# Splitting the expert-pair combine by lower and higher expert so half of it loads early, with reworked routing weights and Pool index-column copies

A Trainium2 kernel in raw Bass, reviewed for correctness before it was run.

## The reference

~~~python
import numpy as np
import jax
import jax.numpy as jnp
def _softmax(x, axis=-1):
    return jax.nn.softmax(x, axis=axis)
def _gelu(x):
    return jax.nn.gelu(x, approximate=True)
def _silu(x):
    return jax.nn.silu(x)
def _sigmoid(x):
    return jax.nn.sigmoid(x)
def _layernorm(x, axis=-1, eps=1e-05):
    m = jnp.mean(x, axis=axis, keepdims=True)
    v = jnp.var(x, axis=axis, keepdims=True)
    return (x - m) / jnp.sqrt(v + eps)
def _scatter_add(tgt, idx, src, axis=0):
    return tgt.at[idx].add(src)
def _segment_sum(src, seg, n):
    return jax.ops.segment_sum(src, seg, n)
kernel_name = 'mk_gnn_ffn_d1_gnn_r32_bd2e38'
def setup_inputs(seed: int=0):
    np.random.seed(seed)
    _w = jnp.asarray
    def _rec_inputs():
        import jax
        import jax.numpy as jnp
        _gk = jax.random.key(seed)
        x = -0.0002117 + 1 * jax.random.normal(jax.random.fold_in(_gk, 1), (3125, 256), jnp.float32)
        _s = jax.random.randint(jax.random.fold_in(_gk, 2), (25000,), 0, 3125, jnp.int32)
        _d = jax.random.randint(jax.random.fold_in(_gk, 3), (25000,), 0, 3125, jnp.int32)
        _loop = jnp.arange(3125, dtype=jnp.int32)
        src = jnp.concatenate([_s, _d, _loop])
        dst = jnp.concatenate([_d, _s, _loop])
        _o = jnp.argsort(dst, stable=True)
        src = src[_o]
        dst = dst[_o]
        return (x, src, dst)
    x, src, dst = _rec_inputs()
    def _L0_gnn_setup():
        import jax, jax.numpy as jnp
        import numpy as np
        N_NODES = 3125
        N_EDGES = 100000
        D = 256
        key = jax.random.key(seed)
        ks = jax.random.split(key, 6)
        x = jax.random.normal(ks[0], (N_NODES, D), dtype=jnp.float32)
        edge_src = jax.random.randint(ks[1], (N_EDGES,), 0, N_NODES, dtype=jnp.int32)
        edge_dst = jax.random.randint(ks[2], (N_EDGES,), 0, N_NODES, dtype=jnp.int32)
        w = jnp.ones((1,), dtype=jnp.float32) * 3.0
        W1 = jax.random.normal(ks[3], (64, D), dtype=jnp.float32) * 0.05
        W2 = jax.random.normal(ks[4], (32, 64), dtype=jnp.float32) * 0.1
        W3 = jax.random.normal(ks[5], (D, 32), dtype=jnp.float32) * 0.1
        return {'x': x, 'edge_src': edge_src, 'edge_dst': edge_dst, 'w': w, 'W1': W1, 'W2': W2, 'W3': W3}
    _L0_gnn_all = _L0_gnn_setup()
    _L0_gnn_in = {k: v for k, v in _L0_gnn_all.items() if k in ('w', 'W1', 'W2', 'W3')}
    del _L0_gnn_all
    def _L0_ffn_setup():
        import jax, jax.numpy as jnp
        import numpy as np
        E = 8
        K = 2
        D = 256
        H = 512
        DOUT = 256
        EPS = 1e-05
        key = jax.random.key(seed)
        ks = jax.random.split(key, 9)
        s = 0.02
        return {'x': jax.random.normal(ks[0], (4, 256, D), jnp.float32), 'gamma': 1.0 + 0.05 * jax.random.normal(ks[1], (D,), jnp.float32), 'beta': 0.05 * jax.random.normal(ks[2], (D,), jnp.float32), 'Wr': 0.01 * jax.random.normal(ks[3], (D, E), jnp.float32), 'br': jnp.zeros((E,), jnp.float32), 'W1': s * jax.random.normal(ks[4], (E, D, H), jnp.float32), 'b1': s * jax.random.normal(ks[5], (E, H), jnp.float32), 'W2': s * jax.random.normal(ks[6], (E, H, DOUT), jnp.float32), 'b2': s * jax.random.normal(ks[7], (E, DOUT), jnp.float32)}
    _L0_ffn_all = _L0_ffn_setup()
    _L0_ffn_in = {k: v for k, v in _L0_ffn_all.items() if k in ('gamma', 'beta', 'Wr', 'br', 'W1', 'b1', 'W2', 'b2')}
    del _L0_ffn_all
    return {'x': x, 'src': src, 'dst': dst, 'L0_gnn_w': _L0_gnn_in['w'], 'L0_gnn_W1': _L0_gnn_in['W1'], 'L0_gnn_W2': _L0_gnn_in['W2'], 'L0_gnn_W3': _L0_gnn_in['W3'], 'L0_ffn_gamma': _L0_ffn_in['gamma'], 'L0_ffn_beta': _L0_ffn_in['beta'], 'L0_ffn_Wr': _L0_ffn_in['Wr'], 'L0_ffn_br': _L0_ffn_in['br'], 'L0_ffn_W1': _L0_ffn_in['W1'], 'L0_ffn_b1': _L0_ffn_in['b1'], 'L0_ffn_W2': _L0_ffn_in['W2'], 'L0_ffn_b2': _L0_ffn_in['b2']}
def reference(x, src, dst, L0_gnn_w, L0_gnn_W1, L0_gnn_W2, L0_gnn_W3, L0_ffn_gamma, L0_ffn_beta, L0_ffn_Wr, L0_ffn_br, L0_ffn_W1, L0_ffn_b1, L0_ffn_W2, L0_ffn_b2):
    import jax
    import jax.numpy as jnp
    def _L0_gnn_ref(x, edge_src, edge_dst, w, W1, W2, W3):
        import jax, jax.numpy as jnp
        import numpy as np
        N_NODES = 3125
        N_EDGES = 100000
        D = 256
        agg = jax.ops.segment_sum(x[edge_dst], edge_src, num_segments=N_NODES)
        y = agg + w * x
        h = jax.nn.relu(jnp.einsum('nd,hd->nh', y, W1))
        h = jax.nn.relu(jnp.einsum('nh,gh->ng', h, W2))
        h = jax.nn.relu(jnp.einsum('ng,og->no', h, W3))
        return h + x
    def _L0_ffn_ref(x, gamma, beta, Wr, br, W1, b1, W2, b2):
        import jax, jax.numpy as jnp
        import numpy as np
        E = 8
        K = 2
        D = 256
        H = 512
        DOUT = 256
        EPS = 1e-05
        mu = jnp.mean(x, axis=-1, keepdims=True)
        var = jnp.mean(jnp.square(x - mu), axis=-1, keepdims=True)
        xn = (x - mu) * jax.lax.rsqrt(var + EPS) * gamma + beta
        logits = jnp.einsum('bsd,de->bse', xn, Wr) + br
        top_vals, top_idx = jax.lax.top_k(logits, K)
        w = jax.nn.softmax(top_vals, axis=-1)
        w_full = jnp.einsum('bsk,bske->bse', w, jax.nn.one_hot(top_idx, E, dtype=w.dtype))
        y = jnp.zeros(x.shape[:-1] + (DOUT,), x.dtype)
        for e in range(E):
            h = jax.nn.gelu(jnp.einsum('bsd,dh->bsh', xn, W1[e]) + b1[e], approximate=False)
            y_e = jnp.einsum('bsh,hd->bsd', h, W2[e]) + b2[e]
            y = y + y_e * w_full[..., e, None]
        return y
    x = x + _L0_gnn_ref(_layernorm(x, axis=-1), src, dst, L0_gnn_w, L0_gnn_W1, L0_gnn_W2, L0_gnn_W3)
    x = x + _L0_ffn_ref(_layernorm(x, axis=-1)[None], L0_ffn_gamma, L0_ffn_beta, L0_ffn_Wr, L0_ffn_br, L0_ffn_W1, L0_ffn_b1, L0_ffn_W2, L0_ffn_b2)[0]
    return x
_drawn_inputs = setup_inputs
def setup_inputs(seed=0):
    import zlib
    import numpy as np
    out = dict(_drawn_inputs(seed))
    spreads = {'L0_ffn_br': (0.0, 0.312)}
    factors = {'L0_ffn_gamma': 8.0,
     'L0_ffn_beta': 8.0,
     'L0_ffn_Wr': 3.117,
     'L0_ffn_b1': 22.076,
     'L0_ffn_b2': 8.0}
    for name, (base, spread) in spreads.items():
        noise = np.random.default_rng([zlib.crc32(name.encode()), seed]).standard_normal(out[name].shape)
        drawn = base * np.exp(spread * noise) if base else spread * noise
        out[name] = jnp.asarray(drawn.astype(out[name].dtype))
    for name, factor in factors.items():
        out[name] = (out[name] * factor).astype(out[name].dtype)
    return out
~~~

## The kernel before

This version passed the check below.

Parts that the change does not touch are left out, as marked.

~~~python
from contextlib import ExitStack
import concourse.bass as bass
from concourse import mybir
from concourse.alu_op_type import AluOpType as ALU
F32 = mybir.dt.float32
BF16 = mybir.dt.bfloat16
I32 = mybir.dt.int32
ACT = mybir.ActivationFunctionType
AX = mybir.AxisListType
P = 128
N = 3125
E = 53125
D = 256
T = 125
NT = N // T
G = 5
NG = NT // G
F1, F2 = 64, 32
EC = E // T
WD = 5
NQ = T // WD
NW = NT * NQ
CH = P
WC = WD * NT
WB = 4
NC = -(-NQ // WB)
MAX_ROUNDS = -(-E // CH)
NX = 8
H = 512
KD, KH = D // P, H // P
NB = (2 * N + NX * (P - 1)) // P
MIN_QUADS = -(-(-(-2 * N // P)) // 4)
MAX_QUADS = NB // 4
EPS = 1e-5
MAGIC = 12582912.0
BIG = 3.0e38
def build(nc, x, src, dst, gnn_w, gW1, gW2, gW3, gamma, beta, Wr, br, W1, b1, W2, b2, out):
    ctx = ExitStack()
    with ctx:
        def sb(name, shape, dt, where=ctx):
            return where.enter_context(nc.sbuf_tensor(name, shape, dt))
        def sem(name):
            return ctx.enter_context(nc.semaphore(name))
        def ds(start, size):
            return bass.DynSlice(start, size)
        key_dram = nc.dram_tensor("edge_key", [E], F32, kind="Internal").ap()
        kl_dram = nc.dram_tensor("edge_key_lo", [E + CH, 2], F32, kind="Internal").ap()
        tok_dram = nc.dram_tensor("token_rows", [N, D], F32, kind="Internal").ap()
        pair_dram = nc.dram_tensor("pair_rows", [2 * N + NB * P, D], F32, kind="Internal").ap()
        res = sb("res", [T, NT, D], F32)
        z = sb("z", [T, NT, F1], F32)
        w1_sb = sb("w1_sb", [P, NX, KD, H], F32)
        w2_sb = sb("w2_sb", [P, NX, KH, D], F32)
        ident = sb("ident", [P, P], F32)
        ident16 = sb("ident16", [P, P], BF16)
# ... lines 56 to 67 left out
        gW2T = sb("gW2T", [F1, F2], F32)
        gW3T = sb("gW3T", [P, D], F32)
        h2T = sb("h2T", [P, G, T], F32)
        wr_sb = sb("wr_sb", [P, KD, NX], F32)
        w_sb = sb("w_sb", [P, 1], F32)
        tile1 = sb("tile1", [T, NT], F32)
        ex_m8 = sb("ex_m8", [T, NT, NX], F32)
        logit = sb("logit", [T, NT, NX], F32)
        wgt = sb("wgt", [T, NT, 2], F32)
        thr = sb("thr", [T, NG], F32)
        rounds_f = sb("rounds_f", [1, 4], F32)
        rounds_i = sb("rounds_i", [1, 1], I32)
        psum = ctx.enter_context(nc.psum_tensor("psum", [P, 8, 512], F32))
        acc = psum[:, 0:4, :].rearrange("p b c -> p (b c)")
        L = {n: sem("load_" + n) for n in ("edges", "nextrow", "small", "few", "bcast", "experts")}
        x_in = [sem(f"load_x{g}") for g in range(NG)]
        c_pool, c_dve, c_pe = sem("const_pool"), sem("const_dve"), sem("const_pe")
        c_act, c_more = sem("const_act"), sem("const_more")
        link_dve, link_round, link_late = sem("link_dve"), sem("link_round"), sem("link_late")
# ... lines 87 to 102 left out
        tok_pool, tok_dve = sem("tok_ready_pool"), sem("tok_ready_dve")
        tok_stored, tokT_psum, tokT_sb = sem("tok_stored"), sem("tokT_psum"), sem("tokT_sb")
        logitT_psum, logitT_sb = sem("logitT_psum"), sem("logitT_sb")
        logit_psum, logit_sb = sem("logit_psum"), sem("logit_sb")
        r_dve, r_pe, r_act = sem("r_dve"), sem("r_pe"), sem("r_act")
        pair_oh, pair_mm = sem("pair_oh"), sem("pair_mm")
        slots_ready, gcol_ready, scol_ready = sem("slots_ready"), sem("gcol_ready"), sem("scol_ready")
        xg_in = [sem(f"xg_in{i}") for i in range(4)]
        xgT_psum, xgT_sb, up_psum, up_sb = sem("xgT_psum"), sem("xgT_sb"), sem("up_psum"), sem("up_sb")
        w1_copied, gelu_sb = sem("w1_copied"), sem("gelu_sb")
        down_psum, down_sb = sem("down_psum"), sem("down_sb")
        scattered = [sem(f"scattered{i}") for i in range(4)]
        fin_in = [sem(f"fin_in{g}") for g in range(NG)]
        fin_half, fin_done, out_stored = sem("fin_half"), sem("fin_done"), sem("out_stored")
        early = ExitStack()
        start_f = sb("start_f", [T, NG + 1], F32, early)
        start_i = sb("start_i", [T, NG], I32, early)
        gath = sb("gath", [T, NG, CH, 2], F32, early)
        keyT = sb("keyT", [P, 2, NW], BF16, early)
        xn = sb("xn", [T, 2, G, D], F32, early)
        stats = sb("stats", [T, NT, 6], F32, early)
        mv = sb("mv", [T, NT, 2], F32, early)
# ... lines 125 to 133 left out
        prep = ExitStack()
        edge_i = sb("edge_i", [T, 2, EC], I32, prep)
        next_i = sb("next_i", [T, 1], I32, prep)
        edge_f = sb("edge_f", [T, 2, EC], F32, prep)
        next_f = sb("next_f", [T, 1], F32, prep)
# ... lines 139 to 157 left out
        b2_sb = sb("b2_sb", [P, NX, D], F32, lt)
        gidx = sb("gidx", [P, NB], I32, lt)
        sidx = sb("sidx", [P, NB], I32, lt)
        ebi = sb("ebi", [1, NB], I32, lt)
        quads_i = sb("quads_i", [1, 1], I32, lt)
        tok = sb("tok", [T, NT, D], F32, lt)
        mlp = ExitStack()
        y1 = sb("y1", [T, NT, F1], F32, mlp)
# ... lines 166 to 171 left out
        std_2 = sb("std_2", [T, NT], F32, mlp)
        rstd2 = sb("rstd2", [T, NT], F32, mlp)
        tokT = sb("tokT", [P, KD, G, T], F32, mlp)
        logitT = sb("logitT", [NX, G, T], F32, mlp)
        mlp.close()
        route = ExitStack()
        rt = [sb(f"rt{i}", [T, NT, NX], F32, route) for i in range(4)]
        mask = sb("mask", [T, 2, NT, NX], F32, route)
        sel = sb("sel", [T, NT, NX], BF16, route)
        top = sb("top", [T, 4, NT], F32, route)
        tot = sb("tot", [P, NX, NT], F32, route)
        blk = sb("blk", [P, 4, NX], F32, route)
        pos = sb("pos", [T, 2, NT], F32, route)
        pblk = sb("pblk", [T, 2, NT], F32, route)
        pblk16 = sb("pblk16", [T, 2, NT], BF16, route)
        plane16 = sb("plane16", [T, 2, NT], BF16, route)
        tile16 = sb("tile16", [T, NT], BF16, route)
        pairno16 = sb("pairno16", [T, 2, NT], BF16, route)
        oh_lane = sb("oh_lane", [T, 2, P, NT], BF16, route)
        oh_blk = sb("oh_blk", [T, 2, NB, NT], BF16, route)
        oh_val = sb("oh_val", [T, 2, 2, NB, NT], BF16, route)
        slot = sb("slot", [P, 6, NB], F32, route)
        pair_no = sb("pair_no", [T, 2], F32, route)
        spare_row = sb("spare_row", [P, 1], F32, route)
        quads_f = sb("quads_f", [1, 1], F32, route)
        ebt = sb("ebt", [1, NB, NX], F32, route)
        ebf = sb("ebf", [1, NB], F32, route)
        route.close()
        gcol = sb("gcol", [P, 4], I32, lt)
        scol = sb("scol", [P, 4], I32, lt)
        xg = sb("xg", [P, 4, D], F32, lt)
        xgT = sb("xgT", [P, 2, KD, P], F32, lt)
        w1_now = sb("w1_now", [P, 2, KD, H], F32, lt)
        up = sb("up", [P, 2, KH, P], F32, lt)
# ... lines 206 to 208 left out
        def chain(eng, s):
# ... lines 210 to 215 left out
            def start(base):
                st["base"], st["n"] = base, 0
            return done, settle, start, st
        def spread(eng, to, from_, s):
            for p0, p1 in ((0, 112), (112, T)):
                eng.dma_start(to[p0:p1], from_[p0:p1]).then_inc(s, 16)
        AT_DVE = (0, 2, 4)
        AT_ACT = (1, 3)
        LAG = 4
        H3 = (6, 7, 0)
        TURN = (1, 2)
        AFFINE_POOL = 3
        halves = ((0, 3), (3, 5))
        SET = 5
        def at_count(r, kt, g):
            mine = AT_DVE if g in AT_DVE else AT_ACT
            return (at_dve if g in AT_DVE else at_act), (r * NT + kt) * len(mine) + mine.index(g) + 2
        def tok_ready(g):
            return (tok_pool, g + 1) if g < AFFINE_POOL else (tok_dve, g + 1 - AFFINE_POOL)
        def fin(g):
            n = G * 2 * D
            flat = (w1_sb if g < 3 else w2_sb)[0:T].rearrange("p e k h -> p (e k h)")
            return flat[:, (g % 3) * n:(g % 3 + 1) * n].rearrange("p (t d) -> p t d", t=G)
        x_t = x.rearrange("(t p) d -> p t d", p=T)
        out_t = out.rearrange("(t p) d -> p t d", p=T)
        tok_t = tok_dram.rearrange("(t p) d -> p t d", p=T)
        pair_t = pair_dram[0:2 * N, :].rearrange("(t p k) d -> p t k d", p=T, k=2)
        block = ctx.enter_context(nc.Block())
        def tiles_in_pairs(eng, body):
            with eng.Fori(0, (NT - 1) // 2) as i:
                body(2 * i + 1, 1)
                body(2 * i + 2, 0)
        def middle_quads(eng):
            return eng.value_load(quads_i[0:1, 0:1], min_val=MIN_QUADS - 3, max_val=MAX_QUADS - 3)
        def all_blocks(eng, middle, body):
            for b in range(8):
                body(b, b % 4, b // 4, False)
            with eng.Fori(2, middle + 2) as i:
                for j in range(4):
                    body(4 * i + j, j, i, False)
            for j in range(4):
                body(4 * (middle + 2) + j, j, middle + 2, True)
        def static(b):
            return isinstance(b, int)
        @block.sync
        def _(sp):
# ... lines 262 to 269 left out
            for g in range(NG):
                spread(sp, res[:, g * G:(g + 1) * G, :], x_t[:, g * G:(g + 1) * G, :], x_in[g])
            sp.dma_start(wr_sb[:], Wr.rearrange("(a p) e -> p a e", p=P)).then_inc(L["few"], 16)
            sp.dma_start(w_sb[:], gnn_w.rearrange("(a b) -> a b", a=1).broadcast_to([P, 1])).then_inc(L["few"], 16)
# ... lines 274 to 279 left out
            sp.wait_ge(got_key, 16 * NG)
            sp.dma_start(w1_sb[:].rearrange("p e k h -> p (e k) h"),
                         W1.rearrange("e (k p) h -> p (e k) h", p=P)).then_inc(L["experts"], 16)
            sp.dma_start(w2_sb[:].rearrange("p e k h -> p (e k) h"),
                         W2.rearrange("e (k p) h -> p (e k) h", p=P)).then_inc(L["experts"], 16)
            sp.wait_ge(res_ready, NG)
            sp.wait_ge(y_ready, 1)
            sp.dma_start(gam[:], gamma.rearrange("(a d) -> a d", a=1).broadcast_to([T, D])).then_inc(L["bcast"], 16)
            sp.dma_start(bet[:], beta.rearrange("(a d) -> a d", a=1).broadcast_to([T, D])).then_inc(L["bcast"], 16)
            sp.dma_start(br_sb[:], br.rearrange("(a d) -> a d", a=1).broadcast_to([T, NX])).then_inc(L["bcast"], 16)
            sp.dma_start(b2_sb[:], b2.rearrange("(a e) h -> a e h", a=1).broadcast_to([P, NX, D])).then_inc(L["experts"], 16)
            for g in range(NG):
                sp.wait_ge(*tok_ready(g))
                spread(sp, tok_t[:, g * G:(g + 1) * G, :], tok[:, g * G:(g + 1) * G, :], tok_stored)
            sp.wait_ge(slots_ready, 1)
            middle = middle_quads(sp)
            for i in range(4):
                sp.wait_ge(scattered[i], 16 * (middle + 3))
            for g in range(NG):
                spread(sp, fin(g), pair_t[:, g * G:(g + 1) * G, :, :].rearrange("p t k d -> p t (k d)"), fin_in[g])
        @block.gpsimd
        def _(pool):
            pool.iota(iota[:], pattern=[[1, P]], base=0, channel_multiplier=0,
                      allow_small_or_imprecise_dtypes=True).then_inc(c_pool, 1)
            pool.iota(part[:], pattern=[[0, 1]], base=0, channel_multiplier=1,
                      allow_small_or_imprecise_dtypes=True).then_inc(c_pool, 1)
            pool.memset(ones[:], 1.0).then_inc(c_pool, 1)
            pool.memset(eps[:], EPS).then_inc(c_pool, 1)
            pool.memset(eps2[:], EPS * EPS).then_inc(c_pool, 1)
# ... lines 309 to 324 left out
            for g in range(NG):
                pool.indirect_dma_start(out=rows[:, g, :], out_offset=None,
                                        in_=key_dram.rearrange("(r c) -> r c", c=EC),
                                        in_offset=bass.IndirectOffsetOnAxis(ap=row_i[:, g:g + 1], axis=0)
                                        ).then_inc(row_got, 16)
            def gather_edges():
                for g in range(NG):
                    pool.indirect_dma_start(out=gath[:, g, :, :].rearrange("p c k -> p (c k)"), out_offset=None,
                                            in_=kl_dram,
                                            in_offset=bass.IndirectOffsetOnAxis(ap=start_i[:, g:g + 1], axis=0)
                                            ).then_inc(got_key, 16)
            def add_normalised(g):
                grp = slice(g * G, (g + 1) * G)
                pool.wait_ge(xn_ready, (g + 1) * G)
                pool.tensor_tensor(res[:, grp, :], res[:, grp, :], xn[:, g % 2, :, :], ALU.add).then_inc(res_ready, 1)
            add_normalised(0)
            pool.wait_ge(idx_ready, 1)
# ... lines 342 to 345 left out
            pool.wait_ge(rounds_ready, 1)
            n_rounds = pool.value_load(rounds_i[0:1, 0:1], min_val=1, max_val=MAX_ROUNDS)
            with pool.Fori(0, n_rounds) as r:
                pool.wait_ge(idx_ready, r + 2)
                pool.wait_ge(keyT_psum, (r + 1) * 4)
                pool.nop(nofuse=True)
                gather_edges()
            pool.wait_ge(L["bcast"], 48)
            done, settle, start, st = chain(pool, link_affine)
            for g in range(AFFINE_POOL):
                t_ = tok[:, g * G:(g + 1) * G, :]
                pool.wait_ge(tok_norm, g + 1)
                done(pool.tensor_tensor(t_, t_, gam[:].unsqueeze(1).broadcast_to([T, G, D]), ALU.mult))
                settle()
                pool.tensor_tensor(t_, t_, bet[:].unsqueeze(1).broadcast_to([T, G, D]), ALU.add).then_inc(tok_pool, 1)
            def gather_block(b, j):
                pool.tensor_copy(gcol[:, j:j + 1], gidx[:, ds(b, 1)]).then_inc(gcol_ready, 1)
                pool.wait_ge(gcol_ready, b + 1)
                pool.nop(nofuse=True)
                pool.indirect_dma_start(out=xg[:, j, :], out_offset=None, in_=tok_dram,
                                        in_offset=bass.IndirectOffsetOnAxis(ap=gcol[:, j:j + 1], axis=0)
                                        ).then_inc(xg_in[j], 16)
            def gather_ahead(b, j):
                pool.wait_ge(xgT_psum, b + 1)
                gather_block(b + 4, j)
            def scatter_block(b, j):
                pool.wait_ge(down_sb, b + 1)
                pool.tensor_copy(scol[:, j:j + 1], sidx[:, ds(b, 1)]).then_inc(scol_ready, 1)
                pool.wait_ge(scol_ready, b + 1)
                pool.nop(nofuse=True)
                pool.indirect_dma_start(out=pair_dram, out_offset=bass.IndirectOffsetOnAxis(ap=scol[:, j:j + 1], axis=0),
                                        in_=yb[:, j, :], in_offset=None).then_inc(scattered[j], 16)
            def block(b, j, i, last):
                if not last:
                    gather_ahead(b, j)
                if not (static(b) and b < 2):
                    scatter_block(b - 2, (j - 2) % 4)
            pool.wait_ge(slots_ready, 1)
            pool.wait_ge(tok_stored, 32 * NG)
            for j in range(4):
                gather_block(j, j)
            middle = middle_quads(pool)
            all_blocks(pool, middle, block)
            for j in (2, 3):
                scatter_block(4 * (middle + 2) + j, j)
            for j in range(4):
                pool.wait_ge(scattered[j], 16 * (middle + 3))
        @block.scalar
        def _(act):
            act.wait_ge(c_pe, 1)
            act.copy(gW1T[:].rearrange("p k f -> p (k f)"), psum[:, 7, 0:2 * F1]).then_inc(c_act, 1)
            act.copy(gW2T[:], psum[0:F1, 7, 2 * F1:2 * F1 + F2]).then_inc(c_act, 1)
            act.wait_ge(c_more, 2)
            act.copy(gW3T[0:F2, :], psum[0:F2, 7, 160:160 + D]).then_inc(c_act, 1)
# ... lines 400 to 483 left out
            act.wait_ge(r_dve, 1)
            act.activation(top[:, 3, :], top[:, 3, :], ACT.Exp).then_inc(r_act, 1)
            act.wait_ge(L["experts"], 48)
            act.wait_ge(slots_ready, 1)
            def copy_w1(b, j):
# ... lines 489 to 491 left out
                act.copy(w1_now[:, j % 2, :, :].rearrange("p k h -> p (k h)"),
                         w1_sb[:, ds(e, 1), :, :].rearrange("p a k h -> p (a k h)")).then_inc(w1_copied, 1)
            copy_w1(0, 0)
            def block(b, j, i, last):
# ... lines 496 to 503 left out
            for g in range(NG):
                act.wait_ge(fin_done, g + 1)
                spread(act, out_t[:, g * G:(g + 1) * G, :], res[:, g * G:(g + 1) * G, :], out_stored)
            act.wait_ge(out_stored, 32 * NG)
        @block.tensor
        def _(pe):
# ... lines 510 to 558 left out
            with pe.Fori(0, n_rounds) as r:
# ... lines 560 to 577 left out
                def turn(kt, par, g, early):
                    if g == 0:
                        pe.wait_ge(win_sb, r * NT * NC + (kt + 1) * NC)
                    if not (early and g < 2):
                        pe.wait_ge(*at_count(r, kt if g >= 2 else kt - 1, (g - 2) % G))
                    bank = psum[0:T, 6 + (par + g) % 2, :].bitcast(BF16)
                    for h in range(G):
# ... lines 585 to 625 left out
            def third_layer(g):
                for i in range(len(H3)):
                    if g >= 1:
                        pe.wait_ge(h3_used, (g - 1) * len(H3) + i + 1)
                    for t in range(2 * i, min(2 * i + 2, G)):
                        pe.wait_ge(h2_sb, g * 2 + (1 if t < 3 else 2))
                        c = (t % 2) * D
                        last = pe.matmul(psum[0:T, H3[i], c:c + D], h2T[:, t, :], gW3T[:], start=True, stop=True)
# ... lines 634 to 683 left out
            def turn_x(b, j, i):
# ... lines 685 to 687 left out
                for k in range(KD):
                    last = pe.transpose(psum[:, 6 + j % 2, k * P:(k + 1) * P], xg[:, j, k * P:(k + 1) * P], ident[:])
                last.then_inc(xgT_psum, 1)
            def up_mm(b, j):
                pe.wait_ge(w1_copied, b + 1)
# ... lines 693 to 721 left out
        def _(dve):
            done, settle, start, st = chain(dve, link_dve)
            def floor_of(out, in_, add, scale):
                done(dve.tensor_scalar(out, in_, add, scale, ALU.add, ALU.mult))
                settle()
# ... lines 727 to 730 left out
            dve.wait_ge(c_pool, 8)
            dve.tensor_scalar(ident[:], iota[:], part[:], None, ALU.is_equal).then_inc(c_dve, 1)
            dve.tensor_scalar(ident16[:], iota[:], part[:], None, ALU.is_equal).then_inc(c_dve, 1)
            dve.tensor_scalar(later[:], iota[:], part[:], None, ALU.is_gt).then_inc(c_dve, 1)
            done(dve.memset(inv[:], 0.0))
            dve.memset(cnt[:], 0.0).then_inc(at_dve, 1)
# ... lines 737 to 742 left out
            floor_of(hi_f[:], edge_f[:, 1, :], 0.5, 1.0 / T)
            dve.scalar_tensor_tensor(key_f[:], edge_f[:, 0, :], float(NT), hi_f[:], ALU.mult, ALU.add).then_inc(e_dve, 1)
            done(dve.tensor_tensor(junk[0:T, 0:EC - 1], edge_f[:, 0, 0:EC - 1], edge_f[:, 0, 1:EC], ALU.is_gt))
            done(dve.scalar_tensor_tensor(kl_f[:, :, 1], hi_f[:], -float(T), edge_f[:, 1, :], ALU.mult, ALU.add))
# ... lines 747 to 761 left out
            def normalise(g):
# ... lines 763 to 768 left out
                for i, t in enumerate(range(g * G, (g + 1) * G)):
                    dve.tensor_scalar(xn[:, g % 2, i, :], res[:, t, :], mv[:, t, 0:1], rstd[:, t:t + 1],
                                      ALU.subtract, ALU.mult).then_inc(xn_ready, 1)
            dve.wait_ge(e_pe, 1)
            done(dve.tensor_scalar(flag[:, 0:1], psum[:, 6, 0:1], 1.0, None, ALU.min))
# ... lines 774 to 792 left out
            settle()
            dve.tensor_scalar(start_f[:, 0:NG], cnt[:, 3, :], flag[0:T, 1:2], None, ALU.mult).then_inc(e_dve, 1)
            dve.wait_ge(e_dve, 5)
            dve.tensor_copy(start_i[:], start_f[:, 0:NG]).then_inc(idx_ready, 1)
# ... lines 797 to 801 left out
            settle()
            dve.tensor_reduce(largest_size[:], size_row[:], AX.X, ALU.max).then_inc(e_dve, 1)
            def rest_of_hi(g):
                grp = slice(g * G, (g + 1) * G)
# ... lines 806 to 884 left out
            def y_group(g):
                dve.scalar_tensor_tensor(y1[:, g * G:(g + 1) * G, :].rearrange("p t f -> p (t f)"),
                                         z[:, g * G:(g + 1) * G, :].rearrange("p t f -> p (t f)"), w_sb[0:T, :],
                                         acc[0:T, g * G * F1:(g + 1) * G * F1], ALU.mult, ALU.add).then_inc(y_ready, 1)
            def residual_group(g):
                for i in range(len(H3)):
# ... lines 891 to 904 left out
            def normalise2(g):
                dve.wait_ge(tok_std, g + 1)
                done(dve.reciprocal(rstd2[:, g * G:(g + 1) * G], std_2[:, g * G:(g + 1) * G]))
                settle()
                for t in range(g * G, (g + 1) * G):
                    last = dve.tensor_scalar(tok[:, t, :], res[:, t, :], mv2[:, t, 0:1], rstd2[:, t:t + 1],
                                             ALU.subtract, ALU.mult)
                last.then_inc(tok_norm, 1)
            def affine(g):
                t_ = tok[:, g * G:(g + 1) * G, :]
                dve.wait_ge(L["bcast"], 48)
                dve.wait_ge(tok_norm, g + 1)
                done(dve.tensor_tensor(t_, t_, gam[:].unsqueeze(1).broadcast_to([T, G, D]), ALU.mult))
                settle()
                dve.tensor_tensor(t_, t_, bet[:].unsqueeze(1).broadcast_to([T, G, D]), ALU.add).then_inc(tok_dve, 1)
# ... lines 920 to 926 left out
                    normalise2(k - 1)
                    if k - 1 >= AFFINE_POOL:
                        affine(k - 1)
            dve.wait_ge(logit_psum, NG)
            dve.tensor_tensor(logit[:], psum[0:T, 3, P:P + NT * NX].rearrange("p (t e) -> p t e", e=NX),
                              br_sb[:].unsqueeze(1).broadcast_to([T, NT, NX]), ALU.add).then_inc(logit_sb, 1)
            dve.wait_ge(logit_sb, 1)
            def over_experts(v):
                return v.unsqueeze(2).broadcast_to([T, NT, NX])
            def largest(k, v, m, a):
                done(dve.tensor_reduce(m, v, AX.X, ALU.max))
                settle()
                done(dve.tensor_tensor(rt[0][:], v, over_experts(m), ALU.is_equal))
                settle()
                done(dve.tensor_tensor(rt[1][:], rt[0][:], ex_m8[:], ALU.mult))
                settle()
                done(dve.tensor_reduce(a, rt[1][:], AX.X, ALU.min))
                settle()
                done(dve.tensor_tensor(mask[:, k, :, :], ex_m8[:], over_experts(a), ALU.is_equal))
                settle()
            largest(0, logit[:], top[:, 0, :], top[:, 1, :])
            done(dve.scalar_tensor_tensor(rt[2][:].rearrange("p t e -> p (t e)"), mask[:, 0, :, :].rearrange("p t e -> p (t e)"),
                                          -BIG, logit[:].rearrange("p t e -> p (t e)"), ALU.mult, ALU.add))
            settle()
            largest(1, rt[2][:], top[:, 2, :], top[:, 1, :])
            dve.tensor_tensor(top[:, 3, :], top[:, 2, :], top[:, 0, :], ALU.subtract).then_inc(r_dve, 1)
            dve.tensor_tensor(sel[:], mask[:, 0, :, :], mask[:, 1, :, :], ALU.add).then_inc(r_dve, 1)
            dve.wait_ge(r_act, 1)
            done(dve.tensor_scalar(top[:, 0, :], top[:, 3, :], 1.0, None, ALU.add))
            settle()
            done(dve.reciprocal(wgt[:, :, 0], top[:, 0, :]))
            settle()
            done(dve.tensor_tensor(wgt[:, :, 1], wgt[:, :, 0], top[:, 3, :], ALU.mult))
            dve.wait_ge(r_pe, 1)
            total = psum[:, 5, 0:NT * NX].rearrange("p (t e) -> p t e", e=NX)
            for e in range(NX):
                done(dve.tensor_tensor_scan(tot[:, e, :], ones[:, 0:NT], total[:, :, e], 0.0, ALU.mult, ALU.add))
            settle()
            floor_of(blk[:, 0, :], tot[:, :, NT - 1], P - 0.5, 1.0 / P)
            done(dve.tensor_tensor_scan(blk[:, 1, :], ones[:, 0:NX], blk[:, 0, :], 0.0, ALU.mult, ALU.add))
            settle()
            done(dve.tensor_tensor(blk[:, 2, :], blk[:, 1, :], blk[:, 0, :], ALU.subtract))
            settle()
            done(dve.tensor_scalar(blk[:, 3, :], blk[:, 2, :], float(P), None, ALU.mult))
            done(dve.tensor_tensor(rt[3][:], psum[0:T, 4, 0:NT * NX].rearrange("p (t e) -> p t e", e=NX),
                                   tot[0:T, :, :].rearrange("p e t -> p t e"), ALU.add))
            settle()
            done(dve.tensor_tensor(rt[2][:], rt[3][:], total[0:T], ALU.subtract))
            settle()
            done(dve.tensor_tensor(rt[3][:], rt[2][:], blk[0:T, 3, :].unsqueeze(1).broadcast_to([T, NT, NX]), ALU.add))
            settle()
            for k in range(2):
                done(dve.tensor_tensor(rt[k][:], mask[:, k, :, :], rt[3][:], ALU.mult))
                settle()
                done(dve.tensor_reduce(pos[:, k, :], rt[k][:], AX.X, ALU.add))
                done(dve.tensor_scalar(pair_no[:, k:k + 1], part[0:T, :], 2.0, float(k), ALU.mult, ALU.add))
            settle()
            floor_of(pblk[:], pos[:], 0.5, 1.0 / P)
            done(dve.tensor_copy(pblk16[:], pblk[:]))
            done(dve.tensor_copy(tile16[:], tile1[:]))
            for k in range(2):
                done(dve.tensor_scalar(pairno16[:, k, :], ones[0:T, 0:NT], pair_no[:, k:k + 1], None, ALU.mult))
            done(dve.scalar_tensor_tensor(plane16[:].rearrange("p k t -> p (k t)"), pblk[:].rearrange("p k t -> p (k t)"),
                                          -float(P), pos[:].rearrange("p k t -> p (k t)"), ALU.mult, ALU.add))
            settle()
            for k in range(2):
                def over(v, n):
                    return v.unsqueeze(1).broadcast_to([T, n, NT])
                done(dve.tensor_tensor(oh_lane[:, k, :, :], count_up[0:T, :, :], over(plane16[:, k, :], P), ALU.is_equal))
                done(dve.tensor_tensor(oh_blk[:, k, :, :], count_up[0:T, 0:NB, :], over(pblk16[:, k, :], NB), ALU.is_equal))
                settle()
                done(dve.tensor_tensor(oh_val[:, k, 0, :, :], oh_blk[:, k, :, :], over(tile16[:], NB), ALU.mult))
                dve.tensor_tensor(oh_val[:, k, 1, :, :], oh_blk[:, k, :, :], over(pairno16[:, k, :], NB),
                                  ALU.mult).then_inc(pair_oh, 1)
            done(dve.tensor_tensor(ebt[:], iota[0:1, 0:NB].unsqueeze(2).broadcast_to([1, NB, NX]),
                                   blk[0:1, 1, :].unsqueeze(1).broadcast_to([1, NB, NX]), ALU.is_ge))
            settle()
            done(dve.tensor_reduce(ebf[:], ebt[:], AX.X, ALU.add))
            floor_of(quads_f[:], blk[0:1, 1, NX - 1:NX], 3.5, 0.25)
            done(dve.tensor_scalar(quads_i[:], quads_f[:], -3.0, None, ALU.add))
            settle()
            done(dve.tensor_scalar(ebi[:], ebf[:], float(NX - 1), None, ALU.min))
            settle()
            dve.wait_ge(pair_mm, 2)
            done(dve.tensor_copy(slot[:, 0, :], psum[:, 6, 0:NB]))
            done(dve.tensor_copy(slot[:, 1, :], psum[:, 6, NB:2 * NB]))
            settle()
            floor_of(slot[:, 2, :], slot[:, 1, :], 0.5, 0.5)
            done(dve.scalar_tensor_tensor(slot[:, 3, :], slot[:, 0, :], float(T), slot[:, 2, :], ALU.mult, ALU.add))
            done(dve.scalar_tensor_tensor(slot[:, 4, :], slot[:, 0, :], float(2 * T), slot[:, 1, :], ALU.mult, ALU.add))
            settle()
            done(dve.tensor_scalar(gidx[:], slot[:, 3, :], -float(T), 0.0, ALU.add, ALU.max))
            done(dve.tensor_scalar(slot[:, 5, :], slot[:, 0, :], 0.0, None, ALU.is_equal))
            done(dve.tensor_scalar(spare_row[:], part[:], float(2 * N + 2 * T), None, ALU.add))
            settle()
            done(dve.tensor_scalar(slot[:, 2, :], iota[:, 0:NB], float(P), spare_row[:], ALU.mult, ALU.add))
            settle()
            done(dve.tensor_tensor(slot[:, 3, :], slot[:, 5, :], slot[:, 2, :], ALU.mult))
            settle()
            done(dve.scalar_tensor_tensor(sidx[:], slot[:, 4, :], -float(2 * T), slot[:, 3, :], ALU.add, ALU.add))
            settle()
            dve.engine_nop().then_inc(slots_ready, 1)
            dve.wait_ge(L["experts"], 48)
            def copy_x(b, j):
                dve.wait_ge(xgT_psum, b + 1)
                if not (static(b) and b < 2):
                    dve.wait_ge(up_psum, b - 1)
                dve.tensor_copy(xgT[:, j % 2, :, :].rearrange("p k n -> p (k n)"), psum[:, 6 + j % 2, 0:D]).then_inc(xgT_sb, 1)
            def add_b1(b, j):
                e = dve.value_load(ebi[0:1, ds(b, 1)], min_val=0, max_val=NX - 1)
                dve.wait_ge(up_psum, b + 1)
                if not (static(b) and b < 2):
                    dve.wait_ge(gelu_sb, b - 1)
                dve.tensor_tensor(up[:, j % 2, :, :], psum[:, j % 2, :].rearrange("p (c n) -> p c n", n=P),
                                  b1T[:, ds(e, 1), :].rearrange("p a c -> p (a c)").unsqueeze(2).broadcast_to([P, KH, P]),
                                  ALU.add).then_inc(up_sb, 1)
            def add_b2(b, j, i):
                e = dve.value_load(ebi[0:1, ds(b, 1)], min_val=0, max_val=NX - 1)
                dve.wait_ge(down_psum, b + 1)
                if not (static(b) and b < 4):
                    dve.wait_ge(scattered[j], 16 * i)
                dve.tensor_tensor(yb[:, j, :], psum[:, 4 + j % 2, 0:D], b2_sb[:, ds(e, 1), :].rearrange("p a h -> p (a h)"),
                                  ALU.add).then_inc(down_sb, 1)
            def expert_step(b, j, i, last):
                if not (last and j == 3):
                    copy_x(b + 1, (j + 1) % 4)
                add_b1(b, j)
                if not (static(b) and b < 1):
                    add_b2(b - 1, (j - 1) % 4, i if j >= 1 else i - 1)
            copy_x(0, 0)
            middle = middle_quads(dve)
            all_blocks(dve, middle, expert_step)
            add_b2(4 * (middle + 2) + 3, 3, middle + 2)
            for g in range(NG):
                dve.wait_ge(fin_in[g], 32)
                for k in range(2):
                    for i in range(G):
                        t = g * G + i
                        last = dve.scalar_tensor_tensor(res[:, t, :], fin(g)[:, i, k * D:(k + 1) * D], wgt[:, t, k:k + 1],
                                                        res[:, t, :], ALU.mult, ALU.add)
                    last.then_inc((fin_half, fin_done)[k], 1)
                    if k == 0:
                        dve.wait_ge(fin_half, g + 1)
_INS = ['x', 'src', 'dst', 'L0_gnn_w', 'L0_gnn_W1', 'L0_gnn_W2', 'L0_gnn_W3', 'L0_ffn_gamma', 'L0_ffn_beta',
        'L0_ffn_Wr', 'L0_ffn_br', 'L0_ffn_W1', 'L0_ffn_b1', 'L0_ffn_W2', 'L0_ffn_b2']
_OUTS = [((N, D), 'float32')]
def kernel(**inputs):
    import numpy as _np
    import concourse.bacc as _bacc
    from concourse import mybir as _mybir
    from concourse.bass_utils import run_bass_kernel_spmd as _run
    nc = _bacc.Bacc("TRN2", target_bir_lowering=False, num_devices=1)
    arrays, args = {}, []
    for name in _INS:
        a = _np.ascontiguousarray(inputs[name])
        arrays[f"in_{name}_dram"] = a
        args.append(nc.dram_tensor(f"in_{name}_dram", a.shape, _mybir.dt.from_np(a.dtype), kind="ExternalInput").ap())
    for i, (shape, dtype) in enumerate(_OUTS):
        dt = _mybir.dt.from_np(_np.dtype(dtype))
        args.append(nc.dram_tensor(f"out_{i}_dram", shape, dt, kind="ExternalOutput").ap())
    build(nc, *args)
    r = _run(nc, [arrays], core_ids=[0])
    return r.results[0]["out_0_dram"]
~~~

## The change

Each token's two chosen experts are now ordered by expert number, so pair row 0 always belongs to the lower one, which can never be the last expert. Once every block before the last expert has been scattered, the sync engine loads all the row-0 results into the `tok` buffer, which is idle by then, while the last expert still computes. Only the row-1 results remain to be loaded at the end. The softmax weights move behind `slots_ready`, and Pool copies index columns ahead of the waits that precede its scatter DMAs, to shorten the path into and through the expert loop.

~~~diff
--- before.py
+++ after.py
@@ -73,8 +73,10 @@
         tile1 = sb("tile1", [T, NT], F32)
         ex_m8 = sb("ex_m8", [T, NT, NX], F32)
         logit = sb("logit", [T, NT, NX], F32)
         wgt = sb("wgt", [T, NT, 2], F32)
+        top = sb("top", [T, 12, NT], F32)
+        low_quads = sb("low_quads", [1, 1], I32)
         thr = sb("thr", [T, NG], F32)
         rounds_f = sb("rounds_f", [1, 4], F32)
         rounds_i = sb("rounds_i", [1, 1], I32)
         psum = ctx.enter_context(nc.psum_tensor("psum", [P, 8, 512], F32))
@@ -111,8 +113,9 @@
         xgT_psum, xgT_sb, up_psum, up_sb = sem("xgT_psum"), sem("xgT_sb"), sem("up_psum"), sem("up_sb")
         w1_copied, gelu_sb = sem("w1_copied"), sem("gelu_sb")
         down_psum, down_sb = sem("down_psum"), sem("down_sb")
         scattered = [sem(f"scattered{i}") for i in range(4)]
+        low_in = [sem(f"low_in{g}") for g in range(NG)]
         fin_in = [sem(f"fin_in{g}") for g in range(NG)]
         fin_half, fin_done, out_stored = sem("fin_half"), sem("fin_done"), sem("out_stored")
         early = ExitStack()
         start_f = sb("start_f", [T, NG + 1], F32, early)
@@ -177,9 +180,8 @@
         route = ExitStack()
         rt = [sb(f"rt{i}", [T, NT, NX], F32, route) for i in range(4)]
         mask = sb("mask", [T, 2, NT, NX], F32, route)
         sel = sb("sel", [T, NT, NX], BF16, route)
-        top = sb("top", [T, 4, NT], F32, route)
         tot = sb("tot", [P, NX, NT], F32, route)
         blk = sb("blk", [P, 4, NX], F32, route)
         pos = sb("pos", [T, 2, NT], F32, route)
         pblk = sb("pblk", [T, 2, NT], F32, route)
@@ -192,9 +194,9 @@
         oh_val = sb("oh_val", [T, 2, 2, NB, NT], BF16, route)
         slot = sb("slot", [P, 6, NB], F32, route)
         pair_no = sb("pair_no", [T, 2], F32, route)
         spare_row = sb("spare_row", [P, 1], F32, route)
-        quads_f = sb("quads_f", [1, 1], F32, route)
+        quads_f = sb("quads_f", [1, 2], F32, route)
         ebt = sb("ebt", [1, NB, NX], F32, route)
         ebf = sb("ebf", [1, NB], F32, route)
         route.close()
         gcol = sb("gcol", [P, 4], I32, lt)
@@ -232,11 +234,11 @@
             return (at_dve if g in AT_DVE else at_act), (r * NT + kt) * len(mine) + mine.index(g) + 2
         def tok_ready(g):
             return (tok_pool, g + 1) if g < AFFINE_POOL else (tok_dve, g + 1 - AFFINE_POOL)
         def fin(g):
-            n = G * 2 * D
-            flat = (w1_sb if g < 3 else w2_sb)[0:T].rearrange("p e k h -> p (e k h)")
-            return flat[:, (g % 3) * n:(g % 3 + 1) * n].rearrange("p (t d) -> p t d", t=G)
+            n = G * D
+            flat = w1_sb[0:T].rearrange("p e k h -> p (e k h)")
+            return flat[:, g * n:(g + 1) * n].rearrange("p (t d) -> p t d", t=G)
         x_t = x.rearrange("(t p) d -> p t d", p=T)
         out_t = out.rearrange("(t p) d -> p t d", p=T)
         tok_t = tok_dram.rearrange("(t p) d -> p t d", p=T)
         pair_t = pair_dram[0:2 * N, :].rearrange("(t p k) d -> p t k d", p=T, k=2)
@@ -290,14 +292,20 @@
             sp.dma_start(b2_sb[:], b2.rearrange("(a e) h -> a e h", a=1).broadcast_to([P, NX, D])).then_inc(L["experts"], 16)
             for g in range(NG):
                 sp.wait_ge(*tok_ready(g))
                 spread(sp, tok_t[:, g * G:(g + 1) * G, :], tok[:, g * G:(g + 1) * G, :], tok_stored)
+            sp.wait_ge(tok_stored, 32 * NG)
             sp.wait_ge(slots_ready, 1)
+            lower = sp.value_load(low_quads[0:1, 0:1], min_val=1, max_val=MAX_QUADS)
+            for i in range(4):
+                sp.wait_ge(scattered[i], 16 * lower)
+            for g in range(NG):
+                spread(sp, tok[:, g * G:(g + 1) * G, :], pair_t[:, g * G:(g + 1) * G, 0, :], low_in[g])
             middle = middle_quads(sp)
             for i in range(4):
                 sp.wait_ge(scattered[i], 16 * (middle + 3))
             for g in range(NG):
-                spread(sp, fin(g), pair_t[:, g * G:(g + 1) * G, :, :].rearrange("p t k d -> p t (k d)"), fin_in[g])
+                spread(sp, fin(g), pair_t[:, g * G:(g + 1) * G, 1, :], fin_in[g])
         @block.gpsimd
         def _(pool):
             pool.iota(iota[:], pattern=[[1, P]], base=0, channel_multiplier=0,
                       allow_small_or_imprecise_dtypes=True).then_inc(c_pool, 1)
@@ -357,37 +365,44 @@
                 pool.wait_ge(tok_norm, g + 1)
                 done(pool.tensor_tensor(t_, t_, gam[:].unsqueeze(1).broadcast_to([T, G, D]), ALU.mult))
                 settle()
                 pool.tensor_tensor(t_, t_, bet[:].unsqueeze(1).broadcast_to([T, G, D]), ALU.add).then_inc(tok_pool, 1)
+            def gather_column(b, j):
+                pool.tensor_copy(gcol[:, j:j + 1], gidx[:, ds(b, 1)]).then_inc(gcol_ready, 1)
+            def scatter_column(b, j):
+                pool.tensor_copy(scol[:, j:j + 1], sidx[:, ds(b, 1)]).then_inc(scol_ready, 1)
             def gather_block(b, j):
-                pool.tensor_copy(gcol[:, j:j + 1], gidx[:, ds(b, 1)]).then_inc(gcol_ready, 1)
                 pool.wait_ge(gcol_ready, b + 1)
                 pool.nop(nofuse=True)
                 pool.indirect_dma_start(out=xg[:, j, :], out_offset=None, in_=tok_dram,
                                         in_offset=bass.IndirectOffsetOnAxis(ap=gcol[:, j:j + 1], axis=0)
                                         ).then_inc(xg_in[j], 16)
-            def gather_ahead(b, j):
-                pool.wait_ge(xgT_psum, b + 1)
-                gather_block(b + 4, j)
             def scatter_block(b, j):
+                pool.wait_ge(scol_ready, b + 1)
                 pool.wait_ge(down_sb, b + 1)
-                pool.tensor_copy(scol[:, j:j + 1], sidx[:, ds(b, 1)]).then_inc(scol_ready, 1)
-                pool.wait_ge(scol_ready, b + 1)
                 pool.nop(nofuse=True)
                 pool.indirect_dma_start(out=pair_dram, out_offset=bass.IndirectOffsetOnAxis(ap=scol[:, j:j + 1], axis=0),
                                         in_=yb[:, j, :], in_offset=None).then_inc(scattered[j], 16)
             def block(b, j, i, last):
+                scatters = not (static(b) and b < 2)
+                if scatters:
+                    scatter_column(b - 2, (j - 2) % 4)
                 if not last:
-                    gather_ahead(b, j)
-                if not (static(b) and b < 2):
+                    pool.wait_ge(xgT_psum, b + 1)
+                    gather_column(b + 4, j)
+                    gather_block(b + 4, j)
+                if scatters:
                     scatter_block(b - 2, (j - 2) % 4)
             pool.wait_ge(slots_ready, 1)
             pool.wait_ge(tok_stored, 32 * NG)
+            for j in range(4):
+                gather_column(j, j)
             for j in range(4):
                 gather_block(j, j)
             middle = middle_quads(pool)
             all_blocks(pool, middle, block)
             for j in (2, 3):
+                scatter_column(4 * (middle + 2) + j, j)
                 scatter_block(4 * (middle + 2) + j, j)
             for j in range(4):
                 pool.wait_ge(scattered[j], 16 * (middle + 3))
         @block.scalar
@@ -932,32 +947,34 @@
                               br_sb[:].unsqueeze(1).broadcast_to([T, NT, NX]), ALU.add).then_inc(logit_sb, 1)
             dve.wait_ge(logit_sb, 1)
             def over_experts(v):
                 return v.unsqueeze(2).broadcast_to([T, NT, NX])
-            def largest(k, v, m, a):
+            def largest(v, m, a):
                 done(dve.tensor_reduce(m, v, AX.X, ALU.max))
                 settle()
                 done(dve.tensor_tensor(rt[0][:], v, over_experts(m), ALU.is_equal))
                 settle()
                 done(dve.tensor_tensor(rt[1][:], rt[0][:], ex_m8[:], ALU.mult))
                 settle()
                 done(dve.tensor_reduce(a, rt[1][:], AX.X, ALU.min))
                 settle()
+            def chosen(k, a):
                 done(dve.tensor_tensor(mask[:, k, :, :], ex_m8[:], over_experts(a), ALU.is_equal))
-                settle()
-            largest(0, logit[:], top[:, 0, :], top[:, 1, :])
+            largest(logit[:], top[:, 0, :], top[:, 1, :])
+            chosen(0, top[:, 1, :])
+            settle()
             done(dve.scalar_tensor_tensor(rt[2][:].rearrange("p t e -> p (t e)"), mask[:, 0, :, :].rearrange("p t e -> p (t e)"),
                                           -BIG, logit[:].rearrange("p t e -> p (t e)"), ALU.mult, ALU.add))
             settle()
-            largest(1, rt[2][:], top[:, 2, :], top[:, 1, :])
+            largest(rt[2][:], top[:, 2, :], top[:, 4, :])
+            done(dve.tensor_tensor(top[:, 5, :], top[:, 1, :], top[:, 4, :], ALU.min))
+            done(dve.tensor_tensor(top[:, 6, :], top[:, 1, :], top[:, 4, :], ALU.max))
+            settle()
+            chosen(0, top[:, 5, :])
+            chosen(1, top[:, 6, :])
+            settle()
             dve.tensor_tensor(top[:, 3, :], top[:, 2, :], top[:, 0, :], ALU.subtract).then_inc(r_dve, 1)
             dve.tensor_tensor(sel[:], mask[:, 0, :, :], mask[:, 1, :, :], ALU.add).then_inc(r_dve, 1)
-            dve.wait_ge(r_act, 1)
-            done(dve.tensor_scalar(top[:, 0, :], top[:, 3, :], 1.0, None, ALU.add))
-            settle()
-            done(dve.reciprocal(wgt[:, :, 0], top[:, 0, :]))
-            settle()
-            done(dve.tensor_tensor(wgt[:, :, 1], wgt[:, :, 0], top[:, 3, :], ALU.mult))
             dve.wait_ge(r_pe, 1)
             total = psum[:, 5, 0:NT * NX].rearrange("p (t e) -> p t e", e=NX)
             for e in range(NX):
                 done(dve.tensor_tensor_scan(tot[:, e, :], ones[:, 0:NT], total[:, :, e], 0.0, ALU.mult, ALU.add))
@@ -1001,10 +1018,13 @@
             done(dve.tensor_tensor(ebt[:], iota[0:1, 0:NB].unsqueeze(2).broadcast_to([1, NB, NX]),
                                    blk[0:1, 1, :].unsqueeze(1).broadcast_to([1, NB, NX]), ALU.is_ge))
             settle()
             done(dve.tensor_reduce(ebf[:], ebt[:], AX.X, ALU.add))
-            floor_of(quads_f[:], blk[0:1, 1, NX - 1:NX], 3.5, 0.25)
-            done(dve.tensor_scalar(quads_i[:], quads_f[:], -3.0, None, ALU.add))
+            floor_of(quads_f[:, 0:1], blk[0:1, 1, NX - 1:NX], 3.5, 0.25)
+            done(dve.tensor_scalar(quads_i[:], quads_f[:, 0:1], -3.0, None, ALU.add))
+            settle()
+            floor_of(quads_f[:, 1:2], blk[0:1, 2, NX - 1:NX], 3.5, 0.25)
+            done(dve.tensor_scalar(low_quads[:], quads_f[:, 1:2], 1.0, None, ALU.max))
             settle()
             done(dve.tensor_scalar(ebi[:], ebf[:], float(NX - 1), None, ALU.min))
             settle()
             dve.wait_ge(pair_mm, 2)
@@ -1025,8 +1045,23 @@
             settle()
             done(dve.scalar_tensor_tensor(sidx[:], slot[:, 4, :], -float(2 * T), slot[:, 3, :], ALU.add, ALU.add))
             settle()
             dve.engine_nop().then_inc(slots_ready, 1)
+            dve.wait_ge(r_act, 1)
+            done(dve.tensor_scalar(top[:, 0, :], top[:, 3, :], 1.0, None, ALU.add))
+            done(dve.tensor_tensor(top[:, 7, :], top[:, 1, :], top[:, 4, :], ALU.is_lt))
+            done(dve.tensor_tensor(top[:, 8, :], top[:, 1, :], top[:, 4, :], ALU.is_gt))
+            settle()
+            done(dve.reciprocal(top[:, 9, :], top[:, 0, :]))
+            settle()
+            done(dve.tensor_tensor(top[:, 10, :], top[:, 9, :], top[:, 3, :], ALU.mult))
+            settle()
+            for k in range(2):
+                done(dve.tensor_tensor(top[:, 0, :], top[:, 9, :], top[:, 7 + k, :], ALU.mult))
+                done(dve.tensor_tensor(top[:, 11, :], top[:, 10, :], top[:, 8 - k, :], ALU.mult))
+                settle()
+                done(dve.tensor_tensor(wgt[:, :, k], top[:, 0, :], top[:, 11, :], ALU.add))
+                settle()
             dve.wait_ge(L["experts"], 48)
             def copy_x(b, j):
                 dve.wait_ge(xgT_psum, b + 1)
                 if not (static(b) and b < 2):
@@ -1056,18 +1091,21 @@
             copy_x(0, 0)
             middle = middle_quads(dve)
             all_blocks(dve, middle, expert_step)
             add_b2(4 * (middle + 2) + 3, 3, middle + 2)
+            def add_pair_rows(g, k, rows):
+                for i in range(G):
+                    t = g * G + i
+                    last = dve.scalar_tensor_tensor(res[:, t, :], rows[:, i, :], wgt[:, t, k:k + 1], res[:, t, :],
+                                                    ALU.mult, ALU.add)
+                last.then_inc((fin_half, fin_done)[k], 1)
+            for g in range(NG):
+                dve.wait_ge(low_in[g], 32)
+                add_pair_rows(g, 0, tok[:, g * G:(g + 1) * G, :])
             for g in range(NG):
                 dve.wait_ge(fin_in[g], 32)
-                for k in range(2):
-                    for i in range(G):
-                        t = g * G + i
-                        last = dve.scalar_tensor_tensor(res[:, t, :], fin(g)[:, i, k * D:(k + 1) * D], wgt[:, t, k:k + 1],
-                                                        res[:, t, :], ALU.mult, ALU.add)
-                    last.then_inc((fin_half, fin_done)[k], 1)
-                    if k == 0:
-                        dve.wait_ge(fin_half, g + 1)
+                dve.wait_ge(fin_half, g + 1)
+                add_pair_rows(g, 1, fin(g))
 _INS = ['x', 'src', 'dst', 'L0_gnn_w', 'L0_gnn_W1', 'L0_gnn_W2', 'L0_gnn_W3', 'L0_ffn_gamma', 'L0_ffn_beta',
         'L0_ffn_Wr', 'L0_ffn_br', 'L0_ffn_W1', 'L0_ffn_b1', 'L0_ffn_W2', 'L0_ffn_b2']
 _OUTS = [((N, D), 'float32')]
 def kernel(**inputs):
~~~

## The check

The check is the build for the chip, then a run in the instruction-level simulator with its race detector on. The run must end, and the outputs must be finite and agree with the reference within bounds. The ways it can end:

A. it passes
B. a data race: two accesses to the same memory (SBUF, PSUM or DRAM) that nothing orders, a PSUM bank conflict among them
C. a semaphore race: a wait that different increments can meet, or an increment or clear that is not ordered with a wait and can change what the wait sees
D. deadlock or hang: instructions wait on each other for ever, whether the build finds the cycle, the simulator stops, or the run times out
E. NaN or inf turns up in an output or on the way
F. wrong values: finite, but they differ from the reference by more than the check allows
G. a read of memory that was never written or still holds another tile's data, or an access out of bounds
H. the build refuses the kernel: no space, an operand or instruction that the hardware rules do not allow, or a check of the builder such as low-precision accumulation
I. the chip stops the program with an error

## The review, before the run

**Pool index columns (least trust).** `scatter_column(b - 2, (j - 2) % 4)` is now the first thing in Pool's `block`. It overwrites `scol[:, j']`, which was last the offset operand of the scatter for block b-6. The old code ran the copy after `pool.wait_ge(down_sb, b + 1)`. That wait implied `add_b2` of the same block, which itself waits `scattered[j] >= 16 * i`, so the old scatter had finished.

In the new order, at the start of block b Pool last waited `down_sb >= b-2`, inside `scatter_block(b-3)`. That proves `add_b2(b-3)`, and therefore scatters only up to b-7.

`xgT_psum >= b`, from block b-1, proves gather b-1. That gather was issued in block b-5, whereas scatter b-6 was issued in block b-4. Even FIFO completion on the Pool queue would fall one step short.

With numbers: block 6 writes `scol[:, 0]` for block 4, and scatter 0 used that column. `down_sb >= 4` covers `add_b2(0..3)`, none of which waits on `scattered`. Nothing has observed `scattered[0] >= 16`. The same gap recurs every trip and in the tail loop `for j in (2, 3)`.

If the offset read counts as part of the asynchronous DMA, this is an unordered write against a read. If it counts as finished when Pool issues the DMA, program order closes it. Keeping four columns, one per DMA slot, suggests a column is meant to stay intact until its DMA completes. Values would probably survive either way.

**gcol.** `gather_column(b + 4, j)` follows `wait_ge(xgT_psum, b + 1)`, so gather b has landed. Safe. `gcol_ready` and `scol_ready` still rise once per block, and their waits match.

**Early read of `pair_dram`.** The lower expert is at most 6, so every row-0 result lies in the first `blk[2, 7]` blocks. `low_quads = max(1, ceil(n/4))`, and `16 * lower` on all four semaphores covers blocks 0..4·lower-1. `add_b2` keeps one scatter per slot in flight, so the counts are unambiguous, and `lower <= middle + 3` means no hang. Later scatters write only row-1 or spare rows. The exact rows are disjoint. A detector that treated an indirect write as covering the whole tensor would object, but the old code already overlapped scatters into it.

**`tok` reuse.** The stores are drained by `wait_ge(tok_stored, 32 * NG)` (five groups × two DMAs × 16 = 160). PE's reads precede the logits and so `slots_ready`. Each `low_in[g]` reaches 32, as waited.

**`fin(g)`.** 5 × 1280 = 6400 floats fit in the 8192 per partition of `w1_sb`. The load follows all scatters, so the weights are no longer read.

**`top` lifetime.** It is now read after `slots_ready`, when expert buffers reuse the `route` space. Moving it to the outer scope is right. ACT's `Exp` needs only `r_dve`, so delaying the `r_act` wait cannot deadlock.

**Masks and weights.** `top[1]` and `top[4]` are distinct because the first choice is masked by `-BIG`. `mask[:, 0]` is rewritten after its reader settles. For k=0 the sum is first·(a<b) + second·(a>b), and k=1 swaps the flags. The `top[0]` and `top[11]` rewrites are separated by settles.

**Quad counts.** `blk` plane 2 is still intact, `floor_of` is used as before, and `low_quads` settles before `slots_ready`. The bounds 1..14 hold.

**Final adds.** `fin_half >= g + 1` precedes the row-1 add, and `fin_done` is still per group.

**Space.** About 1.2 KB per partition is added to the outer scope, and `route` gives back 400 bytes. The visible buffers leave room under the roughly 208 KiB the Trainium skill's SBUF page gives as usable, though some allocations are not shown.

Only the `scol` rewrite stays open: no line orders it after the earlier scatter's completion.

A 0.37, B 0.52, C 0.02, D 0.02, E 0.01, F 0.02, G 0.01, H 0.03, I 0.00

Forecast: B

## The result

The version failed with a data race.

~~~text
RaceCondition: Single-core race (core 0)
WRITE(scol) without proper synchronization with prior op READ(scol) that updates scattered0 to 16, but this WRITE only waited on scattered0 >= 0.
Prior Instruction I-331 :  PL DMACopy out=[dt.float32@pair_rows_set:[[256, 13418], [1, 256]]] in=[dt.float32@yb_set:[[1024, 128], [1, 256]], dt.int32@scol_set:[[4, 128], [1, 1]], R[Pool_last_index_329]] queue=qPoolDynamic mode=Copy oob_is_err=True cce_op=AluOpType.bypass single_packet=False ant_dge_precooked=False  update:S[scattered0]+=16
Current Instruction I-374 :  PL TensorCopy out=[dt.int32@scol_set:[[4, 128], [1, 1]]] in=[dt.int32@sidx_set+4:[[56, 128], [1, 1]]]  update:S[scol_ready]++1
~~~

## The repair

A later version passed the same check. Against the failing version:

~~~diff
--- before.py
+++ after.py
@@ -362,52 +362,54 @@
             done, settle, start, st = chain(pool, link_affine)
             for g in range(AFFINE_POOL):
                 t_ = tok[:, g * G:(g + 1) * G, :]
                 pool.wait_ge(tok_norm, g + 1)
                 done(pool.tensor_tensor(t_, t_, gam[:].unsqueeze(1).broadcast_to([T, G, D]), ALU.mult))
                 settle()
                 pool.tensor_tensor(t_, t_, bet[:].unsqueeze(1).broadcast_to([T, G, D]), ALU.add).then_inc(tok_pool, 1)
             def gather_column(b, j):
                 pool.tensor_copy(gcol[:, j:j + 1], gidx[:, ds(b, 1)]).then_inc(gcol_ready, 1)
-            def scatter_column(b, j):
+            def scatter_column(b, j, i):
+                if not (static(b) and b < 4):
+                    pool.wait_ge(scattered[j], 16 * i)
                 pool.tensor_copy(scol[:, j:j + 1], sidx[:, ds(b, 1)]).then_inc(scol_ready, 1)
             def gather_block(b, j):
                 pool.wait_ge(gcol_ready, b + 1)
                 pool.nop(nofuse=True)
                 pool.indirect_dma_start(out=xg[:, j, :], out_offset=None, in_=tok_dram,
                                         in_offset=bass.IndirectOffsetOnAxis(ap=gcol[:, j:j + 1], axis=0)
                                         ).then_inc(xg_in[j], 16)
             def scatter_block(b, j):
                 pool.wait_ge(scol_ready, b + 1)
                 pool.wait_ge(down_sb, b + 1)
                 pool.nop(nofuse=True)
                 pool.indirect_dma_start(out=pair_dram, out_offset=bass.IndirectOffsetOnAxis(ap=scol[:, j:j + 1], axis=0),
                                         in_=yb[:, j, :], in_offset=None).then_inc(scattered[j], 16)
             def block(b, j, i, last):
                 scatters = not (static(b) and b < 2)
                 if scatters:
-                    scatter_column(b - 2, (j - 2) % 4)
+                    scatter_column(b - 2, (j - 2) % 4, i if j >= 2 else i - 1)
                 if not last:
                     pool.wait_ge(xgT_psum, b + 1)
                     gather_column(b + 4, j)
                     gather_block(b + 4, j)
                 if scatters:
                     scatter_block(b - 2, (j - 2) % 4)
             pool.wait_ge(slots_ready, 1)
             pool.wait_ge(tok_stored, 32 * NG)
             for j in range(4):
                 gather_column(j, j)
             for j in range(4):
                 gather_block(j, j)
             middle = middle_quads(pool)
             all_blocks(pool, middle, block)
             for j in (2, 3):
-                scatter_column(4 * (middle + 2) + j, j)
+                scatter_column(4 * (middle + 2) + j, j, middle + 2)
                 scatter_block(4 * (middle + 2) + j, j)
             for j in range(4):
                 pool.wait_ge(scattered[j], 16 * (middle + 3))
         @block.scalar
         def _(act):
             act.wait_ge(c_pe, 1)
             act.copy(gW1T[:].rearrange("p k f -> p (k f)"), psum[:, 7, 0:2 * F1]).then_inc(c_act, 1)
             act.copy(gW2T[:], psum[0:F1, 7, 2 * F1:2 * F1 + F2]).then_inc(c_act, 1)
             act.wait_ge(c_more, 2)
~~~

## Why

The fault is the new place of the `scol` copy. `block` now starts with `scatter_column(b - 2, (j - 2) % 4)`, which runs `pool.tensor_copy(scol[:, j:j + 1], sidx[:, ds(b, 1)])` with no wait of its own. The column it overwrites was last the offset operand of the scatter four blocks earlier. That scatter is an asynchronous DMA, and its end is shown by `scattered[j]`.

Before the change, the copy stood after `pool.wait_ge(down_sb, b + 1)`. DVE raises `down_sb` in `add_b2`, which for every block but the first four waits `dve.wait_ge(scattered[j], 16 * i)` first, to protect `yb`. So the `down_sb` wait also told Pool that the old scatter on that slot had completed. The wait guarded `scol` as well as `yb`. Moving the copy above it removed that protection.

The message can be counted out:

- `scol` has no offset in it, so the column is 0. `sidx_set+4` is index column 4 when read in elements, as the row step of 56 (`NB`) is. Block 4 is the one that pairs the two.
- Its `scatter_column` runs in the static trip b = 6, j = 2. The prior reader, `updates scattered0 to 16`, is the first scatter on slot 0, block 0, issued in trip b = 2.
- By the start of trip 6, Pool's highest `down_sb` wait is 4, from `scatter_block(3)` in trip 5. It covers `add_b2(0..3)`, which skip the `scattered` wait.
- Pool's highest `xgT_psum` wait is 6. It covers gathers up to block 5, and that gather was issued in trip 1, before scatter 0.

Nothing Pool has waited on implies any value of `scattered[0]`. Hence `only waited on scattered0 >= 0`.

Trips 2 to 5 write each column for the first time, so trip 6 is the first that can fail. By the same count the gap recurs in every later trip and in both tail copies.

The cure is the pair of lines `if not (static(b) and b < 4):` and `pool.wait_ge(scattered[j], 16 * i)` before the copy. For block b' on slot b' % 4, exactly b' // 4 earlier scatters have used the slot, so the right count is 16 times that.

The call passes `i if j >= 2 else i - 1`, which is (b - 2) // 4. Trip 6 passes 1 and waits `scattered[0] >= 16`. Trips 8 and 9 also pass 1, for blocks 6 and 7. The tail passes `middle + 2`.

Only one scatter per slot is in flight, so the count cannot be met by another DMA. The scatter waited for was issued earlier by Pool itself, so the wait cannot hang. This orders the write after the read; it does not merely silence the check.

All the repair's lines belong to this cure: the new parameter, the wait and the two call sites. Returning the copy to its place below `wait_ge(down_sb, b + 1)` should also cure it (not run), at the price of the latency the change meant to save.

The rest of the change is unaltered in the version that passed: the early load of row 0 into `tok`, the reordered masks, the delayed weights and the new `fin`. The check therefore accepts them. The failing run stopped at this message, so it does not itself show the later trips or the values.

## On a chip

Nothing shown settles whether a chip would go wrong. The Trainium skill's "DMA: Bandwidth & Descriptors" says Pool-issued DMAs have their descriptors built by Q7 software, but not when the offset column is read for the last time. If that is early, the rewrite four blocks later is harmless; if it were still unread, block 0's rows would go to block 4's destinations without an error.

## The review in hindsight

The review chose the right letter and the right buffer. The deciding step was to ask what the old position of the copy had implied: "That wait implied `add_b2` of the same block, which itself waits `scattered[j] >= 16 * i`". It then counted the new position with numbers, "Nothing has observed `scattered[0] >= 16`", at block 6, column 0. That is the pair of accesses the tool reports.

It also closed the other route by which Pool might have learned of the scatter's end, through `xgT_psum`, by comparing when gather and scatter were issued.

It left 0.37 for a pass because the offset read might count as finished at issue. The tool message lists `scol_set` among the DMA's inputs and ties that read to `scattered0`, so the check counts the read as lasting until the DMA's completion. The version before the change had kept the copy behind the completion, which fits that reading without proving it. No real flaw in the argument.

## What to carry to other kernels

When a write is moved above a wait, list everything that wait implied through other engines, not only the buffer it was named for. Here a `down_sb` wait meant for `yb` also protected the offset column. Treat the offset column of an indirect DMA as in use until that DMA's own semaphore has been seen at its full count. For a buffer with several slots, start the count at the first trip that reuses a slot.
